# A change to a kernel

A Trainium2 kernel in raw Bass. Each change is traced through the code before it is run; then its result is given, and at the end why.

## The inputs

The reference program's inputs, by name, type and shape:

~~~text
x: float32 [8, 100, 512]
ctx_2048: float32 [8, 361, 512]
mask_BxSxS2_ff0: float32 [8, 100, 361]
L0_xattn_decay: float32 []
L0_xattn_W_in: float32 [512, 512]
L0_xattn_b_in: float32 [512]
L0_xattn_W_out: float32 [512, 512]
L0_xattn_b_out: float32 [512]
L0_xattn_gamma: float32 [512]
L0_xattn_beta: float32 [512]
L0_ffn_w1: float32 [2048, 512]
L0_ffn_w2: float32 [512, 2048]
L0_ffn_gamma: float32 [512]
L1_xattn_wq: float32 [512, 512]
L1_xattn_bq: float32 [512]
L1_xattn_wk: float32 [512, 512]
L1_xattn_bk: float32 [512]
L1_xattn_wv: float32 [512, 512]
L1_xattn_bv: float32 [512]
L1_xattn_wo: float32 [512, 512]
L1_xattn_bo: float32 [512]
L1_ffn_gate_w: float32 [8, 512]
L1_ffn_gate_b: float32 [8]
L1_ffn_bias: float32 [8]
L1_ffn_w1: float32 [8, 352, 512]
L1_ffn_b1: float32 [8, 352]
L1_ffn_w2: float32 [8, 512, 352]
L1_ffn_b2: float32 [8, 512]
~~~

## The kernel

This version passes the check below. Parts that the changes do not touch are left out, as marked.

~~~python
from contextlib import ExitStack
import concourse.bass as bass
from concourse import mybir
ALU = mybir.AluOpType
ACT = mybir.ActivationFunctionType
AX = mybir.AxisListType
F32 = mybir.dt.float32
F32R = mybir.dt.float32r
BF16 = mybir.dt.bfloat16
FP8 = mybir.dt.float8e4
I32 = mybir.dt.int32
B, S, D = 8, 100, 512
T = 361
P = 128
KC = D // P
NT = 3
TC = -(-T // NT)
TP = 364
HEADS, HD = 16, 32
WARM = (8, 2, 2)
HOLD = 3
HPC = P // HD
VW = HEADS * HD
FF = 2048
FC = FF // P
NW = 4
WP = D * FF // P // NW
E, EH = 8, 352
EC = 118
# ... lines 30 to 39 stand in the diff
QMAX = 127.0
def block_kernel(nc, x, ctxT, mask, decay, win, b_in, wout, b_out, gamma0, beta0, w1, w2, gammaf,
                 wq, bq, wk, bk, wv, bv, wo, bo, gate_w, gate_b, gate_bias, ew1, eb1, ew2, out):
    with ExitStack() as whole:
        def sb(stack, name, shape, dt=F32):
            return stack.enter_context(nc.sbuf_tensor(name, shape, dt))
        sems = {}
        def sem(name):
            if name not in sems:
                sems[name] = whole.enter_context(nc.semaphore(name))
            return sems[name]
        credited = ("g1", "g2", "gelu", "hq0", "hq1", "hqT0", "k_copied", "oQT", "oQb",
                    "o_norm", "o_back", "oT_out", "summ_used", "t1", "t2", "v_copied", "v_mm", "x1", "x2", "x3",
                    *(f"{name}{r}" for name in ("p_copied", "p_turned") for r in range(2)),
                    *(f"{name}{r}" for name in ("exp", "masked", "score") for r in range(HPC)))
# ... lines 55 to 62 stand in the diff
        XR = sb(whole, "XR", [P, B, D])
        ident = sb(whole, "ident", [P, P])
        identb = sb(whole, "identb", [P, P], BF16)
        ones = sb(whole, "ones", [P, P])
        before = sb(whole, "before", [P, P])
        zeros = sb(whole, "zeros", [P, ZW // 2])
        cols = sb(whole, "cols", [P, 48])
        ps = whole.enter_context(nc.psum_tensor("ps", [P, 8, 512], F32))
        def vs(b):
            return VS[:, bass.ds(b * (NT * VW), NT * VW)]
# ... lines 73 to 75 left out
        ahead = sb(a, "ahead", [P, 2, WP])
# ... lines 77 to 101 left out
        def ctx(b):
            return CT[:, b + 1, :] if b < B - 1 else ctx_last[:]
        a.close()
        def stage(w, c):
            if w and c < 2:
                return ahead[:, c]
            at = 2 * NT * VW + (c - 2 * w) * WP
            return VS[:, at:at + WP]
        S_EVEN = S // 16 * 16
        S_PARTS = (slice(0, S_EVEN), slice(S_EVEN, S))
# ... lines 112 to 115 left out
        rr = ExitStack()
        z, b1B = sb(rr, "z", [P, B, ZW]), sb(rr, "b1B", [P, E, EH])
        zT = sb(rr, "zT", [P, KC, S])
        st6c, mvc = sb(rr, "st6c", [P, B, 6]), sb(rr, "mvc", [P, B, 2])
        rsc = sb(rr, "rsc", [P, 2, B])
        gwT, gbB = sb(rr, "gwT", [P, KC, E]), sb(rr, "gbB", [P, 2, E])
        sc, sc2, cand = (sb(rr, n_, [P, B, E]) for n_ in ("sc", "sc2", "cand"))
        hot = sb(rr, "hot", [P, 3, B, E])
        best = sb(rr, "best", [P, 2, B])
        first_ = sb(rr, "first", [P, 2, B])
        iot, region = sb(rr, "iot", [P, B, E]), sb(rr, "region", [P, B, E])
        gate = sb(rr, "gate", [P, 4, B])
# ... lines 128 to 134 stand in the diff
        bb = ExitStack()
        qn = sb(bb, "qn", [P, 2, KC, S])
        maskS = sb(bb, "maskS", [P, 2, T + 1])
        sN = sb(bb, "sN", [P, HPC, TP])
        pE = sb(bb, "pE", [P, HPC, NT * TC + 1])
        pT = sb(bb, "pT", [P, 2 * KC, NT, S])
        sums, oTs = sb(bb, "sums", [P, 2, HEADS]), sb(bb, "oTs", [P, KC, S])
        nmx = sb(bb, "nmx", [P, HEADS])
        oN = sb(bb, "oN", [P, D])
        oQb = sb(bb, "oQb", [P, D], BF16)
# ... lines 145 to 150 left out
        sxB = sb(bb, "sxB", [P, S])
        t1 = sb(bb, "qt", [P, KC, S])
        swqB, bqB = sb(bb, "swqB", [P, KC, S]), sb(bb, "bqB", [P, KC, S])
        bvB, boB, swoB = sb(bb, "bvB", [P, D]), sb(bb, "boB", [P, D]), sb(bb, "swoB", [P, D])
        wqT = sb(bb, "wqT", [P, 2, KC, D], BF16)
        wsm = sb(bb, "wsm", [P, 4, 2, KC])
        bqS = sb(bb, "bqS", [P, KC])
        st6b, mvb = sb(bb, "st6b", [P, 6]), sb(bb, "mvb", [P, 2])
        tb = sb(bb, "tb", [P, 24])
        rinv = sb(bb, "rinv", [P, HEADS])
# ... lines 161 to 170 stand in the diff
        C_EXP = 6
        def batches(body):
            for b in range(B):
                body(b, b % 2, b // 2, b == 0, b == B - 1)
        KV = KC + NT
        EARLY = 17
        def bank_of(q):
            return q % 4 if q < EARLY else q % 2
        def wait_copied(eng, q):
            b, i = divmod(q, KV)
# ... lines 181 to 188 left out
        def context_in(eng, b):
            if b < 2:
                eng.wait_ge(sem(f"ctx_in{b}"), 32)
            elif b == B - 1:
                eng.wait_ge(sem(f"ctx_in{b}"), 48)
            else:
                eng.wait_ge(sem(f"ctx_in{b}"), 16)
        def beside(b):
            at = EARLY + 1 + 5 * b
            if b == B - 1:
# ... lines 199 to 212 stand in the diff
                def turn(self, t):
                    self.base, self.k = t * per, 0
                def __call__(self, ins, by_itself=False):
                    self.k += 1
                    ins.then_inc(sem(name), 1)
                    if by_itself:
                        alone(eng, (name, self.base + self.k))
                    else:
                        eng.wait_ge(sem(name), self.base + self.k)
                def end(self):
# ... lines 223 to 240 left out
        def _(sp):
# ... lines 242 to 249 left out
            for rows in S_PARTS:
                sp.dma_start(XR[rows], x[rows]).then_inc(sem(f"ctx_in{B - 1}"), 16)
# ... lines 252 to 257 left out
                sp.dma_start(stage(1, c), w2[c]).then_inc(sem(f"ahead_in{c}"), 16)
            for t, src in ((gamma0B, gamma0), (beta0B, beta0), (gammafB, gammaf)):
                for rows in S_PARTS:
                    sp.dma_start(t[rows, :], src.partition_broadcast(rows.stop - rows.start)).then_inc(sem("vec_in"), 16)
            sp.wait_ge(sem("summ_ready"), 1)
            sp.dma_start(summ_dram, summ).then_inc(sem("scratch_out"), 16)
            sp.wait_ge(sem("scratch_out"), 16)
            sp.dma_start(summB[0:S], summ_dram[0].partition_broadcast(S)).then_inc(sem("summ_in"), 16)
            for c in range(2, NW):
                sp.wait_ge(sem("ternary"), c - 1)
# ... lines 268 to 281 stand in the diff
            sp.dma_start(wst[:, 1], wo).then_inc(sem("wo_in"), 16)
            for j in range(2):
                sp.dma_start(maskS[0:S, j, 0:T], mask[j]).then_inc(sem(f"mask_in{j}"), 16)
            for t, src in ((bvB, bv), (boB, bo)):
                sp.dma_start(t[0:S, :], src.partition_broadcast(S)).then_inc(sem("bvo_in"), 16)
            sp.wait_ge(sem("wscale"), 3)
            sp.dma_start(swo_dram.rearrange("(j p) -> p j", p=P), wsm[:, 1, 1, :], allow_slow_non_contiguous=True)\
              .then_inc(sem("scratch_out"), 16)
            sp.wait_ge(sem("scratch_out"), 32)
            sp.dma_start(swoB[0:S, :], swo_dram.partition_broadcast(S)).then_inc(sem("bvo_in"), 16)
            def expert_loads(b, j, more):
# ... lines 293 to 296 left out
                sp.dma_start(CT[:, b, 0:KC * EH], ew1[b]).then_inc(sem("experts_in"), 16)
                sp.wait_ge(sem("mixed"), groups_mixed((b + 1) * KC))
                for rows in (slice(0, EVEN), slice(EVEN, EC)):
                    sp.dma_start(vs(b)[rows, 0:3 * D], ew2[b, rows]).then_inc(sem("experts_in"), 16)
            sp.wait_ge(sem("wq_t"), 8)
            sp.dma_start(gwT[:], gate_w).then_inc(sem("c_in"), 16)
            sp.dma_start(gbB[0:S, 0, :], gate_b.partition_broadcast(S)).then_inc(sem("c_in"), 16)
            sp.dma_start(gbB[0:S, 1, :], gate_bias.partition_broadcast(S)).then_inc(sem("c_in"), 16)
            sp.dma_start(b1B[:], eb1.partition_broadcast(P)).then_inc(sem("c_in"), 16)
            def keep_x(b):
                sp.wait_ge(sem("x3"), after(b + 1))
                sp.dma_start(sums_out[b * S:(b + 1) * S], XR[0:S, b, :]).then_inc(sem("x_kept"), 16)
            for b in range(B):
                expert_loads(b, b % 2, b + 2 < B)
                if b > 1:
# ... lines 312 to 331 stand in the diff
            def step(ins):
                n[0] += 1
                ins.then_inc(sem("pool_setup"), 1)
                g.wait_ge(sem("pool_setup"), n[0])
            step(g.iota(ident[:], [[1, P]], base=0, channel_multiplier=-1, allow_small_or_imprecise_dtypes=True))
            step(g.tensor_scalar(before[:], ident[:], 0.0, None, ALU.is_gt))
            step(g.tensor_scalar(ident[:], ident[:], 0.0, None, ALU.is_equal))
            step(g.tensor_copy(identb[:], ident[:]))
            step(g.memset(ones[:], 1.0))
            step(g.memset(zeros[:], 0.0))
# ... lines 342 to 345 left out
            def rsqrt(dst, src, tmp, eps, tag, count, width=1):
                g.tensor_scalar(tmp, src, eps, None, ALU.add).then_inc(sem(tag + "_t"), 1)
                g.wait_ge(sem(tag + "_t"), count)
                half = cols[0:S, C_HALF:C_HALF + 1]
                half = half if width == 1 else half.to_broadcast([S, width])
                return g.tensor_tensor(dst, tmp, half, ALU.pow)
            g.wait_ge(sem("mv_all"), B)
            rsqrt(rs0[0:S, :], mv0[0:S, :, 1], rs0[0:S, :], LN_EPS, "rs_all", 1, B).then_inc(sem("rs_all"), 1)
            def norm_rows(b):
                g.wait_ge(sem("x1"), after(b))
                g.tensor_tensor(xb[0:S], XR[0:S, b, :], beta0B[0:S], ALU.add).then_inc(sem("xb"), 1)
# ... lines 357 to 393 left out
            def norm_x(b):
                alone(g, ("rsB", b + 1), ("xq2b", b))
                g.tensor_scalar(g2[0:S], XR[0:S, b, :], mvb[0:S, 0:1], tb[0:S, 1:2], ALU.subtract, ALU.mult)\
# ... lines 397 to 402 left out
            def with_bo(b):
                g.wait_ge(sem("x3"), after(b))
                g.tensor_tensor(xbo[0:S], XR[0:S, b, :], boB[0:S], ALU.add).then_inc(sem("xbo"), 1)
# ... lines 406 to 408 left out
            def x_out(b):
                g.wait_ge(sem("y2"), b + 1)
                g.wait_ge(sem("xbo"), b + 1)
                g.tensor_tensor(XR[0:S, b, :], y2[0:S], xbo[0:S], ALU.add).then_inc(sem("x3"), 1)
# ... lines 413 to 415 left out
                rsqrt(rsc[0:S, 1, b:b + 1], mvc[0:S, b, 1:2], rsc[0:S, 0, b:b + 1], LN_EPS, "rs_b", roots[0])\
                    .then_inc(sem("rsR"), 1)
            def norm_z(b):
                alone(g, ("rsR", b + 1))
                g.tensor_scalar(z[0:S, b, 0:D], XR[0:S, b, :], mvc[0:S, b, 0:1], rsc[0:S, 1, b:b + 1],
                                ALU.subtract, ALU.mult).then_inc(sem("z"), 1)
            def send(lo, hi, rounds):
                g.wait_ge(sem("slots"), rounds)
                g.wait_ge(sem("shares"), rounds)
# ... lines 425 to 431 stand in the diff
                    routing_tables()
                if b > 1:
                    x_out(b - 2)
                if b:
                    with_bo(b - 1)
                    add_bv(b - 1)
                if b < B - 1:
                    scale_q(b + 1, (b + 1) % 2)
                if b > 1:
# ... lines 441 to 449 left out
            inv = float(HD) ** -0.5
            for m in range(KC):
                g.tensor_scalar(swqB[:, m, :], ones[:, 0:S], wsm[:, 1, 0, m:m + 1], inv, ALU.mult, ALU.mult)\
                 .then_inc(sem("pool_setup"), 1)
                g.tensor_scalar(bqB[:, m, :], ones[:, 0:S], bqS[:, m:m + 1], inv, ALU.mult, ALU.mult)\
                 .then_inc(sem("pool_setup"), 1)
            g.wait_ge(sem("pool_setup"), n[0] + HPC + 2 * KC)
            scale_q(0, 0)
            rstd_b(1)
            norm_x(1)
            def routing_tables():
# ... lines 461 to 469 stand in the diff
                g.iota(z[0:S, :, C_TOK:ZW], [[S, B], [0, ZW - C_TOK]], base=1, channel_multiplier=1,
# ... lines 471 to 496 stand in the diff
            act.activation(cols[:, C_EXP:C_EXP + 1], cols[:, C_DEC:C_DEC + 1], ACT.Exp, scale=-1.0)\
               .then_inc(sem("decay_exp"), 1)
            def copy_keys(q):
                b, m = divmod(q, KV)
                alone(act, ("k_mm", b * KC + m + 1))
                act.activation(CT[:, b, m * TP:(m + 1) * TP], ps[:, bank_of(q), 0:TP], ACT.Identity,
                               bias=biases[:, 1, m:m + 1]).then_inc(sem("k_copied"), 1)
            def weight_sum(w, c):
                if w and c < 2:
# ... lines 506 to 524 left out
            for c in range(NT):
                act.wait_ge(sem("v_mm"), after(NT + c + 1))
                act.copy(vs(1)[0:TC, c * VW:(c + 1) * VW], ps[0:TC, bank_of(KV + KC + c), :]).then_inc(sem("v_copied"), 1)
# ... lines 528 to 544 left out
            for b in range(B):
# ... lines 546 to 554 left out
                for half in range(2):
                    act.wait_ge(sem("t2"), after(b * 2 + 1 + half))
                    act.copy(hqT[:, half * 8:half * 8 + 8, :].rearrange("p k s -> p (k s)"),
                             ps[:, 6 + half, 0:4 * S].bitcast(BF16)).then_inc(sem("hqT0"), 1)
# ... lines 559 to 571 left out
            def copy_wo(half):
                act.wait_ge(sem("wq_t"), KC + 2 * half + 2)
                act.copy(wqT[:, 1, 2 * half:2 * half + 2, :].rearrange("p k n -> p (k n)"), ps[:, 7, :].bitcast(BF16))\
# ... lines 575 to 615 left out
            def second_share(lo, hi, rounds):
                act.wait_ge(sem("gap"), rounds)
                act.activation(gate[0:S, 1, lo:hi], gate[0:S, 0, lo:hi], ACT.Exp).then_inc(sem("gap_exp"), 1)
# ... lines 619 to 637 left out
            def step(s, j, u):
                if started(s):
                    act.wait_ge(sem("h_turned"), s)
                    act.copy(hTe[0:EC, 1 - j].rearrange("p c s -> p (c s)"), ps[0:EC, 5 - j, 0:3 * P])\
                       .then_inc(sem("hT"), 1)
                if within(s, 0):
                    act.wait_ge(sem("h_biased"), s + 1)
                    act.activation(hs[:, j, 0:EH], hb[:, j], ACT.Silu).then_inc(sem("h_act"), 1)
                if started(s):
                    act.wait_ge(sem("y_mm"), s)
                    if s > 2:
                        act.wait_ge(sem(f"y_out{1 - j}"), 16 * ((s - 1) // 2))
                    act.wait_ge(sem("x_taken"), s)
                    act.activation(yb[:, 1 - j], ps[:, 7 - j, :], ACT.Copy, scale=share[:, s - 1:s])\
# ... lines 652 to 655 left out
        def _(pe):
# ... lines 657 to 660 left out
            def weight_total(w):
                pe.wait_ge(sem("abs_sum"), NW * (w + 1))
                pe.matmul(ps[:, 7, 256 + w * NW:256 + (w + 1) * NW], ones[:, :], asum[:, w, :], start=True, stop=True)\
                  .then_inc(sem("pe_once"), 1)
            def keys(b, m, at):
                for k in range(KC):
                    mm = pe.matmul(ps[:, at, 0:TP], wkS[:, k, m * P:(m + 1) * P], ctx(b)[:, k * TP:(k + 1) * TP],
                                   start=(k == 0), stop=(k == KC - 1))
                mm.then_inc(sem("k_mm"), 1)
            def values(b, c, at):
                for k in range(KC):
                    mm = pe.matmul(ps[0:TC, at, :], ctx(b)[:, k * TP + c * TC:k * TP + (c + 1) * TC], wvS[:, k, :],
# ... lines 673 to 702 left out
                chunk(q)
            weight_total(0)
            for q in range(KV + KC, EARLY):
                chunk(q)
            pe.wait_ge(sem("summ_ready"), 1)
            def turn_rows_in(b):
                pe.wait_ge(sem("xqb"), b + 1)
                pe.wait_ge(sem("hqT0"), after(b * 2))
                for k in range(KC):
# ... lines 712 to 720 stand in the diff
                for m in range(4):
                    if not b and m < 2:
                        bank_freed(pe, 2 + m, EARLY)
                    for k in range(KC):
                        mm = pe.matmul(ps[0:S, 2 + m, :], xqT[:, k, :], w1q[:, k * FF + m * 512:k * FF + (m + 1) * 512],
                                       start=(k == 0), stop=(k == KC - 1))
                    mm.then_inc(sem("g1"), 1)
                for q in early:
                    chunk(q)
                pe.wait_ge(sem("hq0"), after(b + 1))
                pe.wait_ge(sem("hq1"), after(b + 1))
                pe.wait_ge(sem("x2"), after(b))
                for half in range(2):
                    for k in range(8):
                        mm = pe.transpose(ps[:, 6 + half, k * S // 2:(k + 1) * S // 2].bitcast(BF16),
                                          hq[0:S, (half * 8 + k) * P:(half * 8 + k + 1) * P], identb[0:S, 0:S])
# ... lines 737 to 753 left out
            def turn_projection(w, k, at):
                pe.wait_ge(sem("wq_b"), (w + 1) * KC)
                for j in range(KC):
                    mm = pe.transpose(at[:, j * P // 2:(j + 1) * P // 2].bitcast(BF16), wstb[:, w, j, k * P:(k + 1) * P],
# ... lines 758 to 764 left out
            def queries(b):
                pe.wait_ge(sem("xq2T"), b + 1)
                pe.transpose(ps[:, 7, KC * S:(KC + 1) * S], tb[0:S, 4:5].to_broadcast([S, P]), ident[0:S, 0:S])
# ... lines 768 to 777 left out
            def scores(b, g):
# ... lines 779 to 782 left out
                for r in range(HPC):
                    at = slice(r * HD, (r + 1) * HD)
                    pe.matmul(ps[0:S, r, 0:T], qn[at, b % 2, g, :], CT[at, b, g * TP:g * TP + T], start=True, stop=True)\
# ... lines 786 to 794 left out
            def mix_group(b, g):
# ... lines 796 to 799 left out
                for c in range(NT):
                    for r in range(HPC):
                        at = c * VW + (g * HPC + r) * HD
                        mm = pe.matmul(ps[r * HD:(r + 1) * HD, 6, g * S:(g + 1) * S], vs(b)[0:TC, at:at + HD],
# ... lines 804 to 815 left out
            both = hot[0:S, 2].rearrange("p b e -> p (b e)")
            def first_places():
                pe.wait_ge(sem("hot"), 1)
# ... lines 819 to 823 left out
            def last_places():
                pe.wait_ge(sem("hot"), 2)
# ... lines 826 to 891 left out
            def hold_clock(products):
                for i in range(products):
                    pe.matmul(ps[:, 6, :], ident[:, :], CT[:, 0, 0:512],
# ... lines 895 to 911 left out
            rows_back(B - 1)
            logits(B - 3, 0)
            pe.wait_ge(sem("oQb"), after(B))
            turn_rows(oQb, "oq_t", B - 1)
            turn_z(B - 2, 1)
            out_rows(B - 1)
            logits(B - 2, 1)
            turn_z(B - 1, 2)
            logits(B - 1, 2)
# ... lines 921 to 937 stand in the diff
                    for c in range(3):
                        mm = pe.transpose(ps[0:EC, 5 - j, c * P:(c + 1) * P], hs[:, 1 - j, c * EC:(c + 1) * EC], ident[:, :])
                    mm.then_inc(sem("h_turned"), 1)
# ... lines 941 to 951 stand in the diff
            blocks(step)
        @block.vector
        def _(dve):
            ch = once = chain(dve, "dve_once", 0)
            ch.turn(0)
            ch(dve.memset(krow, 1.0))
            dve.wait_ge(sem("decay_exp"), 1)
            ch(dve.tensor_scalar(cols[:, C_K:C_K + 1], cols[:, C_EXP:C_EXP + 1], 1.0, None, ALU.add))
            ch(dve.reciprocal(cols[:, C_K + 2:C_K + 3], cols[:, C_K:C_K + 1]))
# ... lines 961 to 976 left out
            def copy_values(q):
# ... lines 978 to 980 left out
                dve.tensor_copy(vs(b)[0:TC, c * VW:(c + 1) * VW], ps[0:TC, bank_of(q), :]).then_inc(sem("v_copied"), 1)
            def row_stats(lo, hi):
                for b in range(lo, hi):
                    once(dve.bn_stats(st0[0:S, b, :], XR[0:S, b, :]))
# ... lines 985 to 1005 left out
            dve.tensor_tensor(xm[:], ps[:, 7, 0:KC * B].rearrange("p (k b) -> p k b", k=KC),
                              biases[:, 2, :].unsqueeze(2).to_broadcast([P, KC, B]), ALU.add).then_inc(sem("xm"), 1)
# ... lines 1008 to 1011 left out
            def rows(b):
                chr_.turn(b)
                xr = XR[0:S, b, :]
# ... lines 1015 to 1027 left out
            def ffn_rows(b, mid):
                xr = XR[0:S, b, :]
# ... lines 1030 to 1055 left out
            def body(b):
                ch.turn(b)
                early, mid, late, last_ = beside(b)
                xr = XR[0:S, b, :]
                for m in range(4):
                    dve.wait_ge(sem("gelu"), after(b * 4 + m + 1))
                    ins = dve.tensor_reduce(tk[0:S, 14 + m:15 + m], h[0:S, m * 512:(m + 1) * 512], AX.X, ALU.max,
                                            apply_absolute_value=True)
                ch(ins)
# ... lines 1065 to 1086 left out
                if b < B - 2:
                    rows(b + 2)
# ... lines 1089 to 1093 left out
            rows(0)
# ... lines 1095 to 1099 left out
            rows(1)
# ... lines 1101 to 1109 left out
            def row_scale(ch, rows, am, scale, inv_):
                ch(dve.tensor_reduce(am, rows, AX.X, ALU.max, apply_absolute_value=True))
                ch(dve.tensor_scalar(scale, am, 1.0 / QMAX, 1e-8, ALU.mult, ALU.max))
                ch(dve.reciprocal(inv_, scale))
            def prep_stats(b):
                chp.turn(b)
                chp(dve.bn_stats(st6b[0:S], XR[0:S, b, :]), True)
# ... lines 1117 to 1123 left out
            def prep_rescale(b):
                dve.wait_ge(sem("q_mm"), b + 1)
                chp(dve.tensor_copy(sxB[:], ps[:, 7, KC * S:(KC + 1) * S]))
                dve.tensor_tensor(t1[:], ps[:, 7, 0:KC * S].rearrange("p (k s) -> p k s", k=KC),
                                  sxB[:].unsqueeze(1).to_broadcast([P, KC, S]), ALU.mult).then_inc(sem("q_taken"), 1)
            def finish1(b):
# ... lines 1130 to 1132 left out
                dve.tensor_tensor(oN[0:S].rearrange("p (h w) -> p h w", h=HEADS),
                                  ps[0:S, 7, :].rearrange("p (h w) -> p h w", h=HEADS),
                                  rinv[0:S].unsqueeze(2).to_broadcast([S, HEADS, HD]), ALU.mult).then_inc(sem("o_norm"), 1)
# ... lines 1136 to 1149 left out
            def x_out(b):
                dve.wait_ge(sem("y2"), b + 1)
                dve.wait_ge(sem("xbo"), b + 1)
                dve.tensor_tensor(XR[0:S, b, :], y2[0:S], xbo[0:S], ALU.add).then_inc(sem("x3"), 1)
            def stats_z(b):
                dve.wait_ge(sem("x3"), after(b + 1))
                ch(dve.bn_stats(st6c[0:S, b, :], XR[0:S, b, :]))
                dve.bn_aggr(mvc[0:S, b, :], st6c[0:S, b, :]).then_inc(sem("mvR"), 1)
            def norm_z(b):
                dve.wait_ge(sem("rsR"), b + 1)
                dve.tensor_scalar(z[0:S, b, 0:D], XR[0:S, b, :], mvc[0:S, b, 0:1], rsc[0:S, 1, b:b + 1],
# ... lines 1161 to 1166 left out
            def over_e(v, n):
                return v.unsqueeze(2).to_broadcast([S, n, E])
            def pick_best(k, lo, hi):
                s_, n = (sc, sc2)[k], hi - lo
                ch(dve.tensor_reduce(best[0:S, k, lo:hi], s_[0:S, lo:hi], AX.X, ALU.max))
                ch(dve.tensor_tensor(cand[0:S, lo:hi], s_[0:S, lo:hi], over_e(best[0:S, k, lo:hi], n), ALU.is_ge))
                ch(dve.scalar_tensor_tensor(out=pick[0:S, lo:hi], in0=cand[0:S, lo:hi], scalar=-float(2 * E),
                                            in1=iot[0:S, lo:hi], op0=ALU.mult, op1=ALU.add))
                ch(dve.tensor_reduce(first_[0:S, k, lo:hi], pick[0:S, lo:hi], AX.X, ALU.min))
                ch(dve.tensor_tensor(hot[0:S, k, lo:hi], pick[0:S, lo:hi], over_e(first_[0:S, k, lo:hi], n), ALU.is_equal))
            def pick_second(lo, hi):
                ch(dve.scalar_tensor_tensor(out=sc2[0:S, lo:hi], in0=hot[0:S, 0, lo:hi], scalar=-3e38, in1=sc[0:S, lo:hi],
                                            op0=ALU.mult, op1=ALU.add))
                pick_best(1, lo, hi)
                ch(dve.tensor_tensor(hot[0:S, 2, lo:hi], hot[0:S, 0, lo:hi], hot[0:S, 1, lo:hi], ALU.add))
                dve.tensor_tensor(gate[0:S, 0, lo:hi], best[0:S, 1, lo:hi], best[0:S, 0, lo:hi], ALU.subtract)\
                   .then_inc(sem("gap"), 1)
            def first_total():
                dve.tensor_reduce(total[0:S, 0], hot[0:S, 2, 0:FIRST].rearrange("p b e -> p e b"), AX.X, ALU.add)\
                   .then_inc(sem("hot"), 1)
            def last_totals():
                for b in range(FIRST, B):
                    i = b - FIRST
                    ins = dve.tensor_tensor(total[0:S, i + 1], total[0:S, i], hot[0:S, 2, b], ALU.add)
                    if b < B - 1:
                        ch(ins)
                ins.then_inc(sem("hot"), 1)
            def make_shares(lo, hi, rounds):
                n = hi - lo
                dve.wait_ge(sem("gap_exp"), rounds)
# ... lines 1197 to 1202 stand in the diff
                   .then_inc(sem("shares"), 1)
            def make_slots(lo, hi, bank, rounds):
                n = hi - lo
                dve.wait_ge(sem("shares"), rounds)
                dve.wait_ge(sem("places"), rounds)
                ch(dve.tensor_tensor(place[0:S, lo:hi], ps[0:S, bank, 0:n * E].rearrange("p (b e) -> p b e", b=n),
                                     region[0:S, lo:hi], ALU.add))
                for k in range(TOPK):
                    ch(dve.tensor_tensor(pick[0:S, lo:hi], hot[0:S, k, lo:hi], place[0:S, lo:hi], ALU.mult))
                    ch(dve.tensor_reduce(slot[0:S, k, lo:hi], pick[0:S, lo:hi], AX.X, ALU.add))
                dve.tensor_copy(slotI[0:S, :, lo:hi], slot[0:S, :, lo:hi]).then_inc(sem("slots"), 1)
            def body(b):
                j = b % 2
                dve.wait_ge(sem(f"mask_in{j}"), 16 * (b // 2) + 16)
                for h_ in range(HEADS):
                    q, n = h_ % HPC, b * KC + h_ // HPC
                    alone(dve, (f"score{q}", after(n + 1)), (f"exp{q}", after(n)))
                    dve.tensor_tensor_reduce(out=sN[0:S, q, 0:T], in0=ps[0:S, q, 0:T], in1=maskS[0:S, j, 0:T],
                                             scale=-1.0, scalar=3.4e38, op0=ALU.add, op1=ALU.min,
                                             accum_out=nmx[0:S, h_:h_ + 1]).then_inc(sem(f"masked{q}"), 1)
                    if h_ == 7 and not b:
                        round_projection(1)
# ... lines 1225 to 1231 stand in the diff
                    if h_ in steps:
                        one, of, other, on = steps[h_]
                        if 0 <= b + of < B:
                            one(b + of)
                        if 0 <= b + on < B:
                            other(b + on)
                    if h_ == 11 and b > 1:
                        stats_z(b - 2)
                dve.tensor_copy(cols[:, 24:25], cols[:, 0:1]).then_inc(sem("mask_used"), 1)
            def projection_scale(w):
                for j in range(KC):
                    ins = dve.tensor_reduce(wsm[:, 0, w, j:j + 1], wst[:, w, j, :], AX.X, ALU.max,
                                            apply_absolute_value=True)
                ch(ins)
# ... lines 1246 to 1252 left out
            def first_picks(lo, hi):
                pick_second(lo, hi)
                first_total()
            route_at = {2: lambda lo, hi: pick_best(0, lo, hi), 4: first_picks,
                        10: lambda lo, hi: make_shares(lo, hi, 1), 11: lambda lo, hi: make_slots(lo, hi, 7, 1)}
# ... lines 1258 to 1284 left out
            finish5(B - 1)
            x_out(B - 1)
            stats_z(B - 1)
            norm_z(B - 1)
            take_logits(B - 2, 1)
            take_logits(B - 1, 2)
            pick_best(0, FIRST, B)
            pick_second(FIRST, B)
            last_totals()
# ... lines 1294 to 1300 stand in the diff
                                      op0=ALU.mult, op1=ALU.add))
            ch(dve.tensor_tensor(need[:, 4], need[:, 3], need[:, 2], ALU.subtract))
# ... lines 1303 to 1308 stand in the diff
            ch(dve.tensor_tensor(blk_p[:], blk_p[:], blk_e[:], ALU.subtract))
            ch(dve.tensor_tensor(blk_q[:], blk_q[:], blk_p[:], ALU.mult))
            ch(dve.tensor_reduce(blk_f[:, 2], blk_q[:], AX.X, ALU.add))
            ch(dve.tensor_scalar(blk_f[:, 3], blk_f[:, 2], float(E * RB), None, ALU.add))
            dve.tensor_copy(blk_r[:], blk_f[:, 3]).then_inc(sem("block_table"), 1)
            ch(dve.tensor_reduce(blk_f[:, 0], blk_e[:], AX.X, ALU.add))
            ch(dve.tensor_scalar(blk_f[:, 1], blk_f[:, 0], float(E - 1), None, ALU.min))
            dve.tensor_copy(blk_x[:], blk_f[:, 1]).then_inc(sem("block_table"), 1)
# ... lines 1317 to 1338 stand in the diff
    from concourse.bass_utils import run_bass_kernel_spmd
    a = {k: np.asarray(v) for k, v in inputs.items()}
    def chunked(w):
        return w.reshape(-1, P, w.shape[-1]).transpose(1, 0, 2)
    def column(v):
        return v.reshape(-1, P).T
    def pieces(w):
        return w.reshape(P, NW, -1).transpose(1, 0, 2)
    ctx = np.concatenate([a["ctx_2048"], np.zeros((B, TP - T, D), np.float32)], 1)
    w2e = np.concatenate([a["L1_ffn_w2"].transpose(0, 2, 1), a["L1_ffn_b2"][:, None, :],
                          np.zeros((E, 1, D), np.float32)], 1)
    laid = [
# ... lines 1351 to 1374 left out
        ("ew1", a["L1_ffn_w1"].transpose(0, 2, 1).reshape(E, KC, P, EH).transpose(0, 2, 1, 3).reshape(E, P, KC * EH)),
        ("eb1", a["L1_ffn_b1"]),
        ("ew2", w2e.reshape(E, 3, EC, D).transpose(0, 2, 1, 3).reshape(E, EC, 3 * D)),
# ... lines 1378 to 1380 left out
    for name, v in laid:
        arrays[f"in_{name}"] = np.ascontiguousarray(v)
        args.append(nc.dram_tensor(f"in_{name}", v.shape, F32, kind="ExternalInput").ap())
    args.append(nc.dram_tensor("out_0", (B, S, D), F32, kind="ExternalOutput").ap())
# ... lines 1385 to 1387 left out
~~~

## The check

Each version is built for the chip and then run in the instruction-level simulator with its race detector on. The run must end, and the outputs must be finite and agree with the reference within bounds. A version can fail by a data race, a semaphore race, a deadlock, NaN or inf, wrong values, a read of memory that it has not written, or a refusal by the build. The simulator fills memory that was never written with NaN and refuses most reads of bytes that still belong to an earlier tile.

## Change 1, to the kernel above

~~~diff
--- before.py
+++ after.py
@@ -30,10 +30,15 @@
 EVEN = EC // 16 * 16
 EHP = 3 * EC
 TOPK = 2
-NBLK = (B * S * TOPK + E * (P - 1)) // P
+BR = P // 2
+NBLK = (B * S * TOPK + E * (BR - 1)) // BR
+STEPS = NBLK // 2
 ZW = D + E + 8
 C_TOK = D + E
-RB = B * S // P + 1
+RB = -(-B * S // BR)
+SECOND = B * S + P
+LIN = B * S * D // P
+LIN_CUT = LIN * 7 // 10
 FIRST = 4
 LN_EPS, RMS_EPS = 1e-5, 1e-6
 MAGIC = 1.5 * 2.0 ** 23
@@ -55,8 +60,8 @@
         def after(count):
             return count + 1
         summ_dram = nc.dram_tensor("summary_rows", [B, D], F32, kind="Internal").ap()
-        slots_in = nc.dram_tensor("slots_in", [(E * RB + 1) * P, ZW], F32, kind="Internal").ap()
-        sums_out = nc.dram_tensor("sums_out", [B * S + P, D], F32, kind="Internal").ap()
+        slots_in = nc.dram_tensor("slots_in", [(E * RB + 1) * BR, ZW], F32, kind="Internal").ap()
+        sums_out = nc.dram_tensor("sums_out", [SECOND + B * S, D], F32, kind="Internal").ap()
         swo_dram = nc.dram_tensor("wo_scales", [D], F32, kind="Internal").ap()
         CT = sb(whole, "CT", [P, B, KC * TP])
         VS = sb(whole, "VS", [P, B * NT * VW])
@@ -128,7 +133,6 @@
         place, pick = sb(rr, "place", [P, B, E]), sb(rr, "pick", [P, B, E])
         slot, slotI = sb(rr, "slot", [P, 2, B]), sb(rr, "slotI", [P, 2, B], I32)
         need, own = sb(rr, "need", [P, 6, E]), sb(rr, "own", [1, E])
-        blk_e, blk_p, blk_q, blk_no = (sb(rr, n_, [1, NBLK, E]) for n_ in ("blk_e", "blk_p", "blk_q", "blk_no"))
         blk_f = sb(rr, "blk_f", [1, 4, NBLK])
         blk_x, blk_r = sb(rr, "blk_x", [1, NBLK], I32), sb(rr, "blk_r", [1, NBLK], I32)
         part, total = sb(rr, "part", [P, 1]), sb(rr, "total", [P, B + 1 - FIRST, E])
@@ -161,10 +165,12 @@
         bb.close()
         cc = ExitStack()
         xin, xT = sb(cc, "xin", [P, 2, ZW]), sb(cc, "xT", [P, 2, KC, P])
-        vacant = sb(cc, "vacant", [P, NBLK])
-        share, backI = sb(cc, "share", [P, NBLK]), sb(cc, "backI", [P, NBLK], I32)
+        vacant = sb(cc, "vacant", [P, STEPS])
+        share, backI = sb(cc, "share", [P, STEPS]), sb(cc, "backI", [P, STEPS], I32)
         hb, hs, hTe = sb(cc, "hb", [P, 2, EH]), sb(cc, "hs", [P, 2, EHP]), sb(cc, "hTe", [P, 2, 3, P])
         yb = sb(cc, "yb", [P, 2, D])
+        w1B, w2B = sb(cc, "w1B", [P, 2, KC * EH]), sb(cc, "w2B", [P, 2, 3 * D])
+        blk_e, blk_p, blk_q, blk_no = (sb(cc, n_, [1, NBLK, E]) for n_ in ("blk_e", "blk_p", "blk_q", "blk_no"))
         cc.close()
         rr.close()
         C_MAGIC, C_NMAGIC, C_HALF, C_DEC, C_K, C_SUM = 0, 1, 2, 3, 4, 5
@@ -199,14 +205,18 @@
                 return range(at, B * KV), (), (), ()
             return range(at, at + 2), (at + 2,), (at + 3,), (at + 4,)
         def blocks(body):
-            for s in range(NBLK + 1):
+            for s in range(STEPS + 1):
                 body(s, s % 2, s // 2)
         def started(s):
             return s > 0
         def within(s, ahead):
-            return s + ahead < NBLK
-        def block_expert(engine, s):
-            return nc.values_load(blk_x[0:1, bass.ds(s, 1)], engines=[engine], min_val=0, max_val=E - 1,
+            return s + ahead < STEPS
+        halves = (slice(0, BR), slice(BR, P))
+        x_lin = XR[:].rearrange("p b d -> p (b d)")
+        s_lin = z[:].rearrange("p b w -> p (b w)")
+        lin_parts = (slice(0, LIN_CUT), slice(LIN_CUT, LIN))
+        def block_expert(engine, s, half):
+            return nc.values_load(blk_x[0:1, bass.ds(2 * s + half, 1)], engines=[engine], min_val=0, max_val=E - 1,
                                   skip_runtime_bounds_check_because="it is a count held to E - 1 when made")
         def chain(eng, name, per):
             class Chain:
@@ -268,14 +278,17 @@
                 sp.dma_start(stage(1, c), w2[c]).then_inc(sem(f"stage_in{c - 2}"), 16)
             def no_slots(rows, blocks_):
                 sp.dma_start(rows.rearrange("(p r) (q c) -> p (r q) c", r=blocks_, q=2),
-                             zeros[:].unsqueeze(1).to_broadcast([P, 2 * blocks_, ZW // 2])).then_inc(sem("slots_zero"), 16)
+                             zeros[0:BR].unsqueeze(1).to_broadcast([BR, 2 * blocks_, ZW // 2])).then_inc(sem("slots_zero"), 16)
             sp.wait_ge(sem("consts"), 1)
-            no_slots(slots_in[0:RB * P], RB)
+            no_slots(slots_in[0:RB * BR], RB)
             for b in range(1, B):
                 sp.wait_ge(sem("summ_used"), after(b))
                 sp.dma_start(summB[0:S], summ_dram[b].partition_broadcast(S)).then_inc(sem("summ_in"), 16)
-                no_slots(slots_in[b * (RB * P):(b + 1) * (RB * P)], RB)
-            no_slots(slots_in[E * RB * P:(E * RB + 1) * P], 1)
+                no_slots(slots_in[b * (RB * BR):(b + 1) * (RB * BR)], RB)
+            no_slots(slots_in[E * RB * BR:(E * RB + 1) * BR], 1)
+            sp.dma_start(sums_out[SECOND:SECOND + B * S].rearrange("(p r) (q c) -> p (r q) c", r=10, q=2),
+                         zeros[0:B * S // 10, 0:D // 2].unsqueeze(1).to_broadcast([B * S // 10, 20, D // 2]))\
+              .then_inc(sem("slots_zero"), 16)
             sp.wait_ge(sem("a_done"), 4)
             sp.dma_start(wst[:, 0], wq).then_inc(sem("wq_in"), 16)
             sp.dma_start(bqS[:], bq).then_inc(sem("wq_in"), 16)
@@ -312,20 +325,28 @@
                     keep_x(b - 2)
             keep_x(B - 2)
             keep_x(B - 1)
-            def load_block(s):
-                n = nc.values_load(blk_r[0:1, bass.ds(s, 1)], engines=[mybir.EngineType.SP], min_val=0, max_val=E * RB,
+            def load_block(s, half):
+                n = nc.values_load(blk_r[0:1, bass.ds(2 * s + half, 1)], engines=[mybir.EngineType.SP], min_val=0, max_val=E * RB,
                                    skip_runtime_bounds_check_because="it is a sum held to E * RB when made")
-                sp.dma_start(xin[:, s % 2], slots_in.rearrange("(n p) w -> n p w", p=P)[n]).then_inc(sem(f"x_in{s % 2}"), 16)
+                sp.dma_start(xin[halves[half], s % 2], slots_in.rearrange("(n p) w -> n p w", p=BR)[n]).then_inc(sem(f"x_in{s % 2}"), 16)
             sp.wait_ge(sem("block_table"), 1)
             sp.wait_ge(sem("sent"), 16 * TOPK * B)
-            for s in range(NBLK):
+            for s in range(STEPS):
                 if s > 1:
                     sp.wait_ge(sem("x_taken"), s - 1)
-                load_block(s)
+                load_block(s, 0)
+                load_block(s, 1)
+            def linear(rows):
+                return rows.rearrange("r d -> (r d)").rearrange("(p c) -> p c", p=P)
             for j in range(2):
-                sp.wait_ge(sem(f"y_out{j}"), 16 * (NBLK // 2))
-            sp.dma_start(out.rearrange("b s d -> (b s) d"), sums_out[0:B * S]).then_inc(sem("x_kept"), 16)
-            sp.wait_ge(sem("x_kept"), 16 * (B + 1))
+                sp.wait_ge(sem(f"y_out{j}"), 16 * (STEPS // 2))
+            for i, at in enumerate(lin_parts):
+                sp.dma_start(x_lin[:, at], linear(sums_out[0:B * S])[:, at]).then_inc(sem(f"x_in{i}"), 16)
+                sp.dma_start(s_lin[:, at], linear(sums_out[SECOND:SECOND + B * S])[:, at]).then_inc(sem(f"x_in{i}"), 16)
+            for i, at in enumerate(lin_parts):
+                sp.wait_ge(sem("x_taken"), STEPS + i + 1)
+                sp.dma_start(linear(out.rearrange("b s d -> (b s) d"))[:, at], x_lin[:, at]).then_inc(sem("x_kept"), 16)
+            sp.wait_ge(sem("x_kept"), 16 * (B + 2))
         @block.gpsimd
         def _(g):
             n = [0]
@@ -425,7 +446,7 @@
                 for b in range(lo, hi):
                     for k in range(TOPK):
                         g.indirect_dma_start(slots_in, bass.IndirectOffsetOnAxis(slotI[0:S, k, b:b + 1], 0), z[0:S, b, :],
-                                             None, bounds_check=E * RB * P - 1).then_inc(sem("sent"), 16)
+                                             None, bounds_check=E * RB * BR - 1).then_inc(sem("sent"), 16)
             def body(b):
                 if b == 1:
                     g.wait_ge(sem("bvo_in"), 48)
@@ -461,9 +482,7 @@
                 g.wait_ge(sem("wq_t"), 8)
                 g.iota(iot[:], [[0, B], [1, E]], base=0, channel_multiplier=0, allow_small_or_imprecise_dtypes=True)\
                  .then_inc(sem("r_setup"), 1)
-                g.iota(region[:], [[0, B], [RB * P, E]], base=0, channel_multiplier=0, allow_small_or_imprecise_dtypes=True)\
-                 .then_inc(sem("r_setup"), 1)
-                g.iota(blk_no[:], [[1, NBLK], [0, E]], base=0, channel_multiplier=0, allow_small_or_imprecise_dtypes=True)\
+                g.iota(region[:], [[0, B], [RB * BR, E]], base=0, channel_multiplier=0, allow_small_or_imprecise_dtypes=True)\
                  .then_inc(sem("r_setup"), 1)
                 g.iota(own[:], [[RB, E]], base=-E * RB, channel_multiplier=0, allow_small_or_imprecise_dtypes=True)\
                  .then_inc(sem("r_setup"), 1)
@@ -471,26 +490,26 @@
                        allow_small_or_imprecise_dtypes=True).then_inc(sem("r_setup"), 1)
                 g.iota(part[:], [[0, 1]], base=B * S + 1, channel_multiplier=1, allow_small_or_imprecise_dtypes=True)\
                  .then_inc(sem("r_setup"), 1)
-                g.wait_ge(sem("r_setup"), 6)
+                g.wait_ge(sem("r_setup"), 5)
             for b in range(B):
                 body(b)
-            g.wait_ge(sem("slots_zero"), 16 * (E + 1))
+            g.wait_ge(sem("slots_zero"), 16 * (E + 2))
             send(0, FIRST, 1)
             with_bo(B - 1)
             rstd_z(B - 2)
             rstd_z(B - 1)
+            g.iota(blk_no[:], [[1, NBLK], [0, E]], base=0, channel_multiplier=0, allow_small_or_imprecise_dtypes=True)\
+             .then_inc(sem("r_setup"), 1)
             send(FIRST, B, 2)
             for j in range(2):
                 g.memset(hs[:, j, EH:EH + 1], 1.0).then_inc(sem("c_setup"), 1)
                 g.memset(hs[:, j, EH + 1:EHP], 0.0).then_inc(sem("c_setup"), 1)
             g.wait_ge(sem("x_kept"), 16 * B)
-            for t in range(NBLK):
+            for t in range(STEPS):
                 g.wait_ge(sem("y_copied"), t + 1)
                 g.wait_ge(sem("x_taken"), t + 1)
-                if t:
-                    g.wait_ge(sem(f"y_out{1 - t % 2}"), 16 * ((t + 1) // 2))
                 g.indirect_dma_start(sums_out, bass.IndirectOffsetOnAxis(backI[:, t:t + 1], 0), yb[:, t % 2, :], None,
-                                     bounds_check=B * S + P - 1, compute_op=ALU.add).then_inc(sem(f"y_out{t % 2}"), 16)
+                                     bounds_check=SECOND + B * S - 1, compute_op=ALU.add).then_inc(sem(f"y_out{t % 2}"), 16)
         @block.scalar
         def _(act):
             act.wait_ge(sem("biases_in"), 48)
@@ -712,9 +731,9 @@
                     mm = pe.transpose(ps[:, 6, k * S // 2:(k + 1) * S // 2].bitcast(BF16), xqb[0:S, k * P:(k + 1) * P],
                                       identb[0:S, 0:S])
                 mm.then_inc(sem("t1"), 1)
+            weight_total(1)
             turn_rows_in(0)
             chunk(EARLY)
-            weight_total(1)
             for b in range(B):
                 early, mid, late, last_ = beside(b)
                 alone(pe, ("xqT", b + 1), ("ternary", NW), ("gelu", after(b * 4)))
@@ -921,17 +940,18 @@
             last_places()
             pe.wait_ge(sem("experts_in"), 48 * E)
             def turn_x(s, j, u):
-                pe.wait_ge(sem(f"x_in{j}"), u * 16 + 16)
+                pe.wait_ge(sem(f"x_in{j}"), u * 32 + 32)
                 for k in range(KC):
                     mm = pe.transpose(ps[:, j, k * P:(k + 1) * P], xin[:, j, k * P:(k + 1) * P], ident[:, :])
                 mm.then_inc(sem("x_turned"), 1)
             def step(s, j, u):
                 if within(s, 0):
-                    e = block_expert(mybir.EngineType.PE, s)
+                    e = block_expert(mybir.EngineType.PE, s, 0)
                     pe.wait_ge(sem("xT"), s + 1)
                     for k in range(KC):
-                        mm = pe.matmul(ps[:, 2 + j, 0:EH], xT[:, j, k, :], CT[:, e, k * EH:(k + 1) * EH],
-                                       start=(k == 0), stop=(k == KC - 1))
+                        for w, rows in zip((CT[:, e, k * EH:(k + 1) * EH], w1B[:, j, k * EH:(k + 1) * EH]), halves):
+                            mm = pe.matmul(ps[rows, 2 + j, 0:EH], xT[:, j, k, rows], w,
+                                           start=(k == 0), stop=(k == KC - 1))
                     mm.then_inc(sem("h_mm"), 1)
                 if started(s):
                     pe.wait_ge(sem("h_act"), s)
@@ -941,11 +961,12 @@
                 if within(s, 1):
                     turn_x(s + 1, 1 - j, u + j)
                 if started(s):
-                    e = block_expert(mybir.EngineType.PE, s - 1)
+                    e = block_expert(mybir.EngineType.PE, s - 1, 0)
                     pe.wait_ge(sem("hT"), s)
                     for c in range(3):
-                        mm = pe.matmul(ps[:, 7 - j, :], hTe[0:EC, 1 - j, c, :], vs(e)[0:EC, c * D:(c + 1) * D],
-                                       start=(c == 0), stop=(c == 2))
+                        for w, rows in zip((vs(e)[0:EC, c * D:(c + 1) * D], w2B[0:EC, 1 - j, c * D:(c + 1) * D]), halves):
+                            mm = pe.matmul(ps[rows, 7 - j, :], hTe[0:EC, 1 - j, c, rows], w,
+                                           start=(c == 0), stop=(c == 2))
                     mm.then_inc(sem("y_mm"), 1)
             pe.wait_ge(sem("block_table"), 2)
             turn_x(0, 0, 0)
@@ -1197,6 +1218,8 @@
                 ch(dve.tensor_scalar(gate[0:S, 0, lo:hi], gate[0:S, 1, lo:hi], 1.0, None, ALU.add))
                 ch(dve.reciprocal(gate[0:S, 2, lo:hi], gate[0:S, 0, lo:hi]))
                 ch(dve.tensor_tensor(gate[0:S, 3, lo:hi], gate[0:S, 1, lo:hi], gate[0:S, 2, lo:hi], ALU.mult))
+                ch(dve.scalar_tensor_tensor(out=z[0:S, lo:hi, C_TOK:ZW], in0=hot[0:S, 1, lo:hi], scalar=float(SECOND),
+                                            in1=z[0:S, lo:hi, C_TOK:ZW], op0=ALU.mult, op1=ALU.add))
                 ch(dve.tensor_tensor(cand[0:S, lo:hi], hot[0:S, 0, lo:hi], over_e(gate[0:S, 2, lo:hi], n), ALU.mult))
                 ch(dve.tensor_tensor(pick[0:S, lo:hi], hot[0:S, 1, lo:hi], over_e(gate[0:S, 3, lo:hi], n), ALU.mult))
                 dve.tensor_tensor(z[0:S, lo:hi, D:D + E], cand[0:S, lo:hi], pick[0:S, lo:hi], ALU.add)\
@@ -1225,7 +1248,7 @@
                     if h_ == 15 and b > 2:
                         if b == 3:
                             dve.wait_ge(sem("c_in"), 64)
-                            dve.wait_ge(sem("r_setup"), 6)
+                            dve.wait_ge(sem("r_setup"), 5)
                         take_logits(b - 3, 7)
                     if b == B - 1 and h_ in route_at:
                         route_at[h_](0, FIRST)
@@ -1294,7 +1317,7 @@
             make_shares(FIRST, B, 2)
             make_slots(FIRST, B, 3, 2)
             dve.wait_ge(sem("counts"), 1)
-            ch(dve.tensor_scalar(need[:, 0], ps[:, 4, 0:E], 1.0 / P, 0.5 - 0.5 / P, ALU.mult, ALU.add))
+            ch(dve.tensor_scalar(need[:, 0], ps[:, 4, 0:E], 1.0 / BR, 0.5 - 0.5 / BR, ALU.mult, ALU.add))
             ch(dve.tensor_scalar(need[:, 1], need[:, 0], MAGIC, None, ALU.add))
             ch(dve.tensor_scalar(need[:, 2], need[:, 1], MAGIC, None, ALU.subtract))
             ch(dve.tensor_tensor_scan(out=need[:, 3], data0=ones[:, 0:E], data1=need[:, 2], initial=0.0,
@@ -1303,6 +1326,7 @@
             ch(dve.tensor_tensor(need[0:1, 5], own[:], need[0:1, 4], ALU.subtract))
             def over_blocks(row):
                 return need[0:1, row].unsqueeze(1).to_broadcast([1, NBLK, E])
+            dve.wait_ge(sem("r_setup"), 6)
             ch(dve.tensor_tensor(blk_e[:], blk_no[:], over_blocks(3), ALU.is_ge))
             ch(dve.tensor_tensor(blk_p[:], blk_no[:], over_blocks(4), ALU.is_ge))
             ch(dve.tensor_tensor(blk_q[:], blk_no[:], over_blocks(5), ALU.add))
@@ -1317,22 +1341,39 @@
             dve.wait_ge(sem("block_table"), 2)
             def copy_x(s, j):
                 dve.wait_ge(sem("x_turned"), s + 1)
-                dve.tensor_copy(xT[:, j].rearrange("p k s -> p (k s)"), ps[:, j, :]).then_inc(sem("xT"), 1)
-            def take_x(s, j, e):
-                dve.tensor_copy(share[:, s:s + 1], xin[:, j, bass.ds(D + e, 1)])
-                ch(dve.tensor_scalar(vacant[:, s:s + 1], xin[:, j, C_TOK:C_TOK + 1], 0.0, part[:], ALU.is_equal, ALU.mult))
-                dve.tensor_scalar(backI[:, s:s + 1], xin[:, j, C_TOK:C_TOK + 1], vacant[:, s:s + 1], -1.0, ALU.add, ALU.add)\
-                   .then_inc(sem("x_taken"), 1)
+                dve.tensor_copy(xT[:, j].rearrange("p k s -> p (k s)"), ps[:, j, :])
+                e = block_expert(mybir.EngineType.DVE, s, 1)
+                if s > 1:
+                    dve.wait_ge(sem("h_mm"), s - 1)
+                dve.tensor_copy(w1B[:, j], CT[:, e, 0:KC * EH]).then_inc(sem("xT"), 1)
+            def take_x(s, j, e, rows, half):
+                row = bass.ds(C_TOK + e, 1)
+                dve.tensor_copy(share[rows, s:s + 1], xin[rows, j, bass.ds(D + e, 1)])
+                ch(dve.tensor_scalar(vacant[rows, s:s + 1], xin[rows, j, row], 0.0, part[rows], ALU.is_equal, ALU.mult))
+                ins = dve.tensor_scalar(backI[rows, s:s + 1], xin[rows, j, row], vacant[rows, s:s + 1], -1.0,
+                                        ALU.add, ALU.add)
+                if half:
+                    ins.then_inc(sem("x_taken"), 1)
             def step(s, j, u):
                 if within(s, 0):
-                    e = block_expert(mybir.EngineType.DVE, s)
-                    take_x(s, j, e)
+                    es = [block_expert(mybir.EngineType.DVE, s, half) for half in range(2)]
+                    for half, rows in enumerate(halves):
+                        take_x(s, j, es[half], rows, half)
+                    if s > 1:
+                        dve.wait_ge(sem("y_mm"), s - 1)
+                    dve.tensor_copy(w2B[0:EC, j], vs(es[1])[0:EC, 0:3 * D])
                     alone(dve, ("h_mm", s + 1))
-                    dve.tensor_tensor(hb[:, j], ps[:, 2 + j, 0:EH], b1B[:, e, :], ALU.add).then_inc(sem("h_biased"), 1)
+                    for half, rows in enumerate(halves):
+                        ins = dve.tensor_tensor(hb[rows, j], ps[rows, 2 + j, 0:EH], b1B[rows, es[half], :], ALU.add)
+                    ins.then_inc(sem("h_biased"), 1)
                 if within(s, 1):
                     copy_x(s + 1, 1 - j)
+            dve.wait_ge(sem("experts_in"), 48 * E)
             copy_x(0, 0)
             blocks(step)
+            for i, at in enumerate(lin_parts):
+                dve.wait_ge(sem(f"x_in{i}"), 32 * (STEPS // 2) + 32)
+                dve.tensor_tensor(x_lin[:, at], x_lin[:, at], s_lin[:, at], ALU.add).then_inc(sem("x_taken"), 1)
 def kernel(**inputs):
     import numpy as np
     import concourse.bacc as bacc
~~~

### Trace

1. Hunks in order.
 - Constants: BR=64, NBLK, STEPS, RB, SECOND, LIN, LIN_CUT.
 - DRAM: `slots_in` and `sums_out` are resized.
 - SBUF: `blk_e/p/q/no` move from rr to cc; `vacant/share/backI` take width STEPS; `w1B`, `w2B` are new.
 - Helpers: `blocks`, `within`, `halves`, `x_lin`, `s_lin`, `block_expert(half)`.
 - SP: zeroing by 64 rows, one more zeroing DMA, two loads per step, a final two-part sum through `x_in`, `x_taken`, `x_kept`.
 - Pool: `r_setup` split 5+1, `slots_zero` E+2, the wait on the other `y_out` removed, new bounds.
 - PE: `weight_total(1)` earlier (bank 7); matmuls into halves of banks 2+j and 7-j.
 - DVE: token offset in `z`, need by BR, weight copies, `take_x` by halves, final adds.

2. Constants. NBLK=(1600+504)//64=32, STEPS=16, RB=13, SECOND=928, LIN=3200, LIN_CUT=2240. At most floor(2104/64)=32 blocks are needed. One expert holds at most 800 rows, which fit 13·64=832. Rounding n/64+0.5-1/128: n=0 gives 0.492→0, n=1 gives 0.508→1, n=64 gives 1.492→1, n=65 gives 1.508→2. `slots_in` has 105 blocks, and the largest index, 104, is in range.

3. Space and aliasing. cc in bytes: xin 4224, xT 4096, three small tiles 192, hb 2816, hs 2832, hTe 3072, yb 4096, w1B 11264, w2B 12288, blk 4096; the sum is 48976. The printed bb tiles through `oQb` are 32208, and sxB, t1, swqB, bqB, the three row tiles and `wqT` add 400+1600+3200+6144+8192=19536, giving 51744 without the omitted ones. cc therefore stays below bb.

4. Does the new `blk_no` iota overwrite live bb bytes? It follows `rstd_z(B - 1)` on Pool. The DVE order is `x_out(B - 1)`, `stats_z(B - 1)` with an increment of `mvR`. The wait inside `rstd_z` is left out, but its rsqrt reads `mvc` of that batch. By then `y2` and `xbo` of batch 7 are consumed. Pool's own `with_bo(B - 1)` is earlier. The reader waits `r_setup` 6 before `blk_e`. The five earlier increments are iot, region, own, z and part, so the DVE wait of 5 in batch 3 counts exactly those; the sixth comes after batch 7.

5. Zeroing. `no_slots` runs 1+7+1=9 times, plus the `sums_out` DMA, making 10=E+2. Each region is 832 rows as 64 partitions × 13. The second region is 800 rows as 80×10, 512 columns as 2×256, and `zeros` has 264 columns. Pool waits 160 before any send, and so before any accumulate.

6. Token column. `z[0:S, lo:hi, C_TOK:ZW]` is 8 wide, one column per expert, and `hot[.,1]` adds 928 only in the second pick's column. A row sent to expert e is read at `C_TOK + e`. A first-pick token yields index 0..799, a second-pick token 928..1727. A vacant row gives 801+p-1=800+p, at most 927. The `ch` wait precedes later DVE work, and `send` waits `shares`. All values are exact in fp32.

7. Loads. `x_in{j}` gains 32 per step. Step s waits u·32+32: s=0 32, s=9 (u=4) 160, s=15 (u=7) 256. For turn_x(s+1) the argument `u + j` gives 0 for s=0 and 1 for s=1, as needed. Reuse at s waits `x_taken` s-1, incremented after the second half of step s-2, whose transposes preceded it through `x_turned`.

8. xT and w1B. The xT copy has no increment; the next DVE copy increments `xT`. ACT/DVE queues are strict FIFO in the Trainium skill's PSUM page, and the register load and `h_mm` wait between them only delay the later copy. The old `w1B[j]` was read in step s-2; `h_mm` ≥ s-1 covers it. The weights are in place: DVE waits `experts_in` 48·E, and each expert has three loads of 16.

9. w2B. Step s writes `w2B[0:EC, j]` after `y_mm` ≥ s-1, which is step s-2's product. PE reads it one iteration later behind `hT` s+1 ← `h_turned` ← `h_act` ← `h_biased`, the last incremented after this copy. Could this wait cycle? For s=2, y_mm 1 comes from PE iteration 1, which needs hT 1 (ACT iteration 1), h_act 1 and x_in for step 2; step 2's load needs x_taken 1 from DVE step 0. None needs DVE step 2. For s=15 the pattern is the same with y_mm 14. No cycle.

10. Half-bank matmuls. Outputs are at partitions 0:64 and 64:128 of banks 2+j and 7-j, each opening with its own start. The Trainium skill's PSUM page makes the clear per bank × 32-partition quadrant, so the groups, in quadrants {0,1} and {2,3}, keep their bits. M=64, and K is 128 or 118. The DVE operands of each half all start at partition 0 or all at 64.

11. Final sum. Each `y_out{j}` reaches 16·8. Loads put 3200 columns into XR (4096 available) and z (8·528=4224). Earlier XR reads by `keep_x` finished before Pool's `x_kept` wait, and `sent` covers the z reads. DVE waits 32·8+32=288 on each x_in. `x_taken` goes 17 and 18, and the stores bring `x_kept` to 16·10. The sums read rows 0..799 and 928..1727, avoiding the dump rows.

12. Removed wait. Step t needs `y_copied` t+1; ACT at s=t+1 waits the same-parity `y_out` to 16·(t//2), so transfer t-2 is done, but t-1 may still be in flight. Do two accumulates meet? Real indices are unique: each token has one first-pick and one second-pick row, used once. Dump rows 800+p can recur at the same p in t-1 and t. The Trainium skill's DMA page warns that an accumulate beside another write of the same bytes loses one. Those rows are never read into `out`, so values survive. Whether the detector resolves the offsets to these rows is not settled here. It remains a real unordered pair on discarded rows. The passing `send` also puts unfenced indirect scatters into one DRAM tensor, so a detector judging by whole tensor would already object there; only one using actual rows would newly object.

13. `weight_total(1)` now precedes `turn_rows_in(0)` and `chunk(EARLY)`. It waits `abs_sum` 8. Could those sums need chunk 17 or the turned rows? The loads of `stage(1, c)` for c=2 and 3 wait `ternary`, which follows `weight_total(0)`, already issued. ACT's printed batch-1 value copies use q=11..13, below 17. The rest of ACT's order is left out; nothing printed shows a dependence. Bank 7's earlier `xm` read precedes `summ_ready`, which PE has waited for.

14. Weighing. The riskiest access is the accumulate on dump rows with the `y_out` wait gone, followed by the moved `weight_total(1)`. For real rows, the +928 term closes the first; output values are unaffected. The counts, shapes and weight-copy waits all close. The forecast is a pass, with a data race on the dump rows as the main alternative.

Verdict before the run: it passes the check (chance of passing: 69 in 100).

### Result

The version failed with a data race.

~~~text
RaceCondition: Single-core race (core 0)
READ(sums_out) without proper synchronization with prior op WRITE(sums_out) that updates y_out0 to 48, but this READ only waited on y_out0 >= 32. Both are SDMA packets (numbered per (queue, engine) ring, over the whole run, in the order their producers registered them): prior is packet #20 on SWDGE queue 0 (qPoolDynamic) engine 15; current is packet #21 on SWDGE queue 0 (qPoolDynamic) engine 15: same ring (engine 15), but no packet from #20 up to (not including) #21 carries DMB, and a bit on the later packet itself orders nothing before it. Remedy: DMB on the earlier packet (or one between the [cut]
Prior Instruction I-1066 :  PL DMACopy out=[dt.float32@sums_out_set:[[512, 1728], [1, 512]]] in=[dt.float32@yb_set:[[1024, 128], [1, 512]], dt.int32@backI_set+4:[[16, 128], [1, 1]], R[Pool_val_1727_1064]] queue=qPoolDynamic mode=Copy oob_is_err=True cce_op=AluOpType.add single_packet=False ant_dge_precooked=False  update:S[y_out0]+=16
Current Instruction I-1071 :  PL DMACopy out=[dt.float32@sums_out_set:[[512, 1728], [1, 512]]] in=[dt.float32@yb_set+512:[[1024, 128], [1, 512]], dt.int32@backI_set+5:[[16, 128], [1, 1]], R[Pool_val_1727_1069]] queue=qPoolDynamic mode=Copy oob_is_err=True cce_op=AluOpType.add single_packet=False ant_dge_precooked=False  update:S[y_out1]+=16
~~~

## Trying a fix

Step 12 found it: the prior accumulate I-1066 updates y_out0 to 48 (t=4), and I-1071 (t=5) is ordered only after y_out0 >= 32. Real rows are disjoint; the dump rows 800+p recur. Two sets of dump rows, by parity, keep the wait removed.

~~~diff
--- before.py
+++ after.py
@@ -37,5 +37,5 @@
 C_TOK = D + E
 RB = -(-B * S // BR)
-SECOND = B * S + P
+SECOND = B * S + 2 * P
 LIN = B * S * D // P
 LIN_CUT = LIN * 7 // 10
@@ -136,5 +136,5 @@
         blk_f = sb(rr, "blk_f", [1, 4, NBLK])
         blk_x, blk_r = sb(rr, "blk_x", [1, NBLK], I32), sb(rr, "blk_r", [1, NBLK], I32)
-        part, total = sb(rr, "part", [P, 1]), sb(rr, "total", [P, B + 1 - FIRST, E])
+        part, total = sb(rr, "part", [P, 2]), sb(rr, "total", [P, B + 1 - FIRST, E])
         bb = ExitStack()
         qn = sb(bb, "qn", [P, 2, KC, S])
@@ -489,5 +489,5 @@
                 g.iota(z[0:S, :, C_TOK:ZW], [[S, B], [0, ZW - C_TOK]], base=1, channel_multiplier=1,
                        allow_small_or_imprecise_dtypes=True).then_inc(sem("r_setup"), 1)
-                g.iota(part[:], [[0, 1]], base=B * S + 1, channel_multiplier=1, allow_small_or_imprecise_dtypes=True)\
+                g.iota(part[:], [[P, 2]], base=B * S + 1, channel_multiplier=1, allow_small_or_imprecise_dtypes=True)\
                  .then_inc(sem("r_setup"), 1)
                 g.wait_ge(sem("r_setup"), 5)
@@ -1350,5 +1350,6 @@
                 row = bass.ds(C_TOK + e, 1)
                 dve.tensor_copy(share[rows, s:s + 1], xin[rows, j, bass.ds(D + e, 1)])
-                ch(dve.tensor_scalar(vacant[rows, s:s + 1], xin[rows, j, row], 0.0, part[rows], ALU.is_equal, ALU.mult))
+                ch(dve.tensor_scalar(vacant[rows, s:s + 1], xin[rows, j, row], 0.0, part[rows, j:j + 1],
+                                     ALU.is_equal, ALU.mult))
                 ins = dve.tensor_scalar(backI[rows, s:s + 1], xin[rows, j, row], vacant[rows, s:s + 1], -1.0,
                                         ALU.add, ALU.add)
~~~

Vacant rows now go to 800+p on even steps and 928+p on odd ones, below SECOND = 1056, so neighbouring accumulates share no row. Step t-2 is covered through `y_copied`, as the message's y_out0 >= 32 shows. `part` grows by 4 bytes, while 4096 bytes of `blk_*` already left rr. The race came only at t=5, which points to row-wise judging. The final sum, not yet reached, is the main remaining risk. Chance of passing: 82 in 100.

The patched version passed the check.

The pass confirms the patched version as a whole; it was not run on a chip. Separate dump rows by parity cure the fault and keep the overlap, for 128 more rows in `sums_out`. "as the message's y_out0 >= 32 shows" is false: at t=5 that covers t=2, while t-2=3 rests on `y_out1` 32 at ACT's s=6. The increment of `y_copied` stands in left-out lines, so this is read from the printed waits. "4096 bytes of `blk_*` already left rr" is 2560, since `NBLK` was 20. No printed line needs the same mend.

## Why change 1 failed

The deciding rule is that an accumulate reads its destination and writes it later, and nothing holds the bytes in between. Two accumulates need an order between them, such as a wait on the earlier one's semaphore, or disjoint rows. Being on one ring does not help, since a later read is not ordered after an earlier write there. Before the change, Pool's wait on the other parity's `y_out` kept neighbouring transfers apart. On a chip additions could be lost, but by the code only in rows 800..927, which `out` never receives, so the output would likely be unharmed (not run).

The trace in hindsight. The forecast was wrong. Step 12 reached the fault and called it "a real unordered pair", yet step 14 forecast a pass because the values survive. The check fails an unordered pair whether or not the bytes are used later.

Step 12's comparison with `send` gave a reason to expect a detector that uses actual rows, because unfenced scatters into one tensor already passed there. That branch pointed to a failure, and the forecast did not follow it. The patched version bears it out: its neighbouring accumulates are still unordered in one tensor, on different rows, and it passed.

To carry over. When a wait between two accumulating DMAs into one tensor is removed, check every destination row for overlap, dump rows included; a shared row is a race to this checker, even if nobody reads it afterwards, unless another wait or an explicit drain still orders the two.
